# A change to a kernel

A Trainium2 kernel in raw Bass. Each change is traced through the code before it is run; then its result is given, and at the end why.

## The kernel

This version passes the check below.

~~~python
from contextlib import ExitStack
import concourse.bass as bass
from concourse import mybir
F32 = mybir.dt.float32
F32R = mybir.dt.float32r
I32 = mybir.dt.int32
U32 = mybir.dt.uint32
ALU = mybir.AluOpType
ACT = mybir.ActivationFunctionType
def bass_dlrm_tower(nc, ids, dense, tables, small_ids, small_tables, w1_pairs, w1_dense, w2, params, out):
    P = 128
    B, D = dense.shape
    NT = len(tables)
    NL = len(small_tables)
    F = NT + NL + 1
    TILES = B // P
    SLOT = 32
    NS = P // SLOT
    NQ = P // NS
    HALF = (F - 1) // 2
    KP = w1_pairs.shape[0]
    NKP = w1_pairs.shape[1]
    H1 = w1_pairs.shape[2]
    H2 = w2.shape[2]
    J1, J2 = H1 // P, H2 // P
    GF = 4
    groups = [list(range(a, min(a + GF, NT))) for a in range(0, NT, GF)]
    NG = len(groups)
    QC = 8
    NCH = NQ // QC
    QB = 4
    KR = 125
    LK = [tbl.shape[0] // KR for tbl in small_tables]
    LKMAX = max(LK)
    RAW, OH = 3, 8
    assert all(k * KR == tbl.shape[0] for k, tbl in zip(LK, small_tables))
    def onehots_before(i):
        return sum(LK[:i])
    with ExitStack() as ctx:
        def sb(name, shape, dt=F32):
            return ctx.enter_context(nc.sbuf_tensor(name, shape, dt))
        def psum(name, shape):
            return ctx.enter_context(nc.psum_tensor(name, shape, F32))
        def sem(name):
            return ctx.enter_context(nc.semaphore(name))
        ids_sb = sb("ids_sb", [P, TILES, NT], I32)
        x_sb = sb("x_sb", [P, TILES, D])
        rows = sb("rows", [P, 2, NT, D])
        small_ids_sb = sb("small_ids_sb", [P, RAW, B], I32)
        table_sb = sb("table_sb", [P, RAW, LKMAX, D])
        table_hi = sb("table_hi", [P, 2, LKMAX, D], F32R)
        table_lo = sb("table_lo", [P, 2, LKMAX, D], F32R)
        onehot = sb("onehot", [P, OH, B], F32R)
        row_no_i = sb("row_no_i", [P, len(set(LK)), LKMAX], I32)
        row_no = sb("row_no", [P, len(set(LK)), LKMAX])
        ident = sb("ident", [P, P])
        featT = sb("featT", [P, TILES, NQ, NS, SLOT])
        xT = sb("xT", [P, TILES, P])
        gram = sb("gram", [P, 2, NQ, F])
        gramT = sb("gramT", [P, 2, F + HALF, SLOT])
        pairs = sb("pairs", [P, 2, F, HALF])
        pairsT = sb("pairsT", [P, 2, NKP, P])
        w1p_sb = sb("w1p_sb", [P, NKP, H1])
        w1d_sb = sb("w1d_sb", [P, 2, H1])
        w1x = sb("w1x", [P, H1])
        w2_sb = sb("w2_sb", [P, J1, H2])
        par_sb = sb("par_sb", [P, J1 + J2 + J2])
        h1T = sb("h1T", [P, 2, J1, P])
        h2T = sb("h2T", [P, 2, J2, P])
        y_sb = sb("y_sb", [1, P, TILES])
        tr_ps = psum("tr_ps", [P, 2, GF, P])
        gram_ps = psum("gram_ps", [P, 2, 2, 512])
        mlp_ps = psum("mlp_ps", [P, 2, 512])
        ids_in, x_in, w1p_in, w1d_in, w2_in, par_in = map(sem, (
            "ids_in", "x_in", "w1p_in", "w1d_in", "w2_in", "par_in"))
        rows_in = [[sem(f"rows_in_{t}_{g}") for g in range(NG)] for t in range(TILES)]
        ident_zero, ident_ready, pad_zero = sem("ident_zero"), sem("ident_ready"), sem("pad_zero")
        w1x_ready = sem("w1x_ready")
        table_in = [sem(f"table_in_{i}") for i in range(NL)]
        small_ids_in = [sem(f"small_ids_in_{i}") for i in range(NL)]
        iota_done, row_no_ready = sem("iota_done"), sem("row_no_ready")
        hi_ready, lo_ready, onehot_made = sem("hi_ready"), sem("lo_ready"), sem("onehot_made")
        onehot_used, lookup_stored = sem("onehot_used"), sem("lookup_stored")
        tr_done = sem("tr_done")
        dense_slot, tr_stored = sem("dense_slot"), sem("tr_stored")
        gram_done = sem("gram_done")
        diag_act, diag_dve = sem("diag_act"), sem("diag_dve")
        gramT_ready, pairs_ready = sem("gramT_ready"), sem("pairs_ready")
        pairsT_done, pairsT_ready = sem("pairsT_done"), sem("pairsT_ready")
        h1_done, h1_ready = sem("h1_done"), sem("h1_ready")
        h2_done, h2_ready = sem("h2_done"), sem("h2_ready")
        y_done, y_ready, y_out = sem("y_done"), sem("y_ready"), sem("y_out")
        LAST = TILES - 1
        def h1_block(t, j):
            if t == LAST:
                return (tr_ps[:, 0, 0, :], tr_ps[:, 1, 0, :], gram_ps[:, 0, 0, 0:P], gram_ps[:, 0, 1, 0:P])[j]
            return mlp_ps[:, j % 2, (j // 2) * P:(j // 2 + 1) * P]
        def turn(t, g):
            return 1 + t * NG + g
        block = ctx.enter_context(nc.Block())
        @block.sync
        def _(sp):
            def small_table(i):
                if i >= RAW:
                    sp.wait_ge(onehot_made, onehots_before(i - RAW + 1))
                src = small_tables[i].rearrange("(p k) d -> p k d", p=KR)
                for part in (slice(0, KR // 16 * 16), slice(KR // 16 * 16, KR)):
                    sp.dma_start(table_sb[part, i % RAW, 0:LK[i], :], src[part]).then_inc(table_in[i], 16)
                every = bass.AP(small_ids.tensor, small_ids[i:i + 1, :].offset, [[0, P], [1, B]])
                sp.dma_start(small_ids_sb[:, i % RAW, :], every).then_inc(small_ids_in[i], 16)
            sp.dma_start(ids_sb[:, :, :], ids.rearrange("(p t) f -> p t f", t=TILES)).then_inc(ids_in, 16)
            small_table(0)
            sp.dma_start(x_sb[:, :, :], dense.rearrange("(p t) d -> p t d", t=TILES)).then_inc(x_in, 16)
            for i in range(1, NL):
                small_table(i)
            sp.dma_start(par_sb[:, :], params).then_inc(par_in, 16)
            sp.dma_start(w1d_sb[:, :, :], w1_dense).then_inc(w1d_in, 16)
            sp.dma_start(w1p_sb[0:KP, :, :], w1_pairs).then_inc(w1p_in, 16)
            sp.dma_start(w2_sb[:, :, :], w2).then_inc(w2_in, 16)
            sp.wait_ge(y_ready, TILES)
            sp.dma_start(out.rearrange("(a p t) o -> a p (t o)", a=1, t=TILES), y_sb[:, :, :]).then_inc(y_out, 16)
            sp.wait_ge(y_out, 16)
        @block.gpsimd
        def _(pool):
            nc.gpsimd.memset(ident[:, :], 0.0).then_inc(ident_zero, 1)
            pool.wait_ge(ident_zero, 1)
            nc.gpsimd.affine_select(out=ident[:, :], in_=ident[:, :], compare_op=ALU.not_equal, fill=1.0,
                                    base=0, pattern=[[-1, P]], channel_multiplier=1).then_inc(ident_ready, 1)
            for m, n in enumerate(sorted(set(LK))):
                last = nc.gpsimd.iota(row_no_i[:, m, :], pattern=[[1, LKMAX]], base=0, channel_multiplier=n)
            last.then_inc(iota_done, 1)
            pool.wait_ge(ids_in, 16)
            for t in range(TILES):
                for g, fs in enumerate(groups):
                    if t >= 2:
                        pool.wait_ge(tr_done, turn(t - 2, g) + 1)
                    for f in fs:
                        pool.indirect_dma_start(
                            out=rows[:, t % 2, f, :], out_offset=None, in_=tables[f][:, :],
                            in_offset=bass.IndirectOffsetOnAxis(ap=ids_sb[:, t, f:f + 1].bitcast(U32), axis=0),
                        ).then_inc(rows_in[t][g], 16)
        def store_features(copy, t, g, n):
            fs = groups[g]
            src = tr_ps[:, n % 2, 0:len(fs), :].rearrange("d f (s q) -> d f s q", s=NS)
            dst = featT[:, t, :, :, 1 + fs[0]:2 + fs[-1]].rearrange("d q s f -> d f s q")
            return copy(dst, src)
        def store_diagonal(copy, t, c, s):
            src = gram_ps[SLOT * s:SLOT * (s + 1), (t * NCH + c) % 2, :, 0:QB * NS * F]
            src = src.rearrange("p b (q r g) -> p b q r g", q=QB, r=NS)[:, :, :, s, :]
            dst = gram[SLOT * s:SLOT * (s + 1), t % 2, c * QC:(c + 1) * QC, :]
            return copy(dst.rearrange("p (b q) g -> p b q g", q=QB), src)
        @block.scalar
        def _(act):
            def features(t, g):
                n = turn(t, g)
                act.wait_ge(tr_done, n + 1)
                store_features(nc.scalar.copy, t, g, n).then_inc(tr_stored, 1)
            def diagonals(t, c):
                act.wait_ge(gram_done, t * NCH + c + 1)
                if c == 0 and t >= 2:
                    act.wait_ge(gramT_ready, t - 1)
                for s in (0, 1):
                    last = store_diagonal(nc.scalar.copy, t, c, s)
                last.then_inc(diag_act, 1)
            def hidden1(t):
                if t >= 2:
                    act.wait_ge(h2_done, J2 * (t - 1))
                for j in range(J1):
                    act.wait_ge(h1_done, t * J1 + j + 1)
                    nc.scalar.activation(h1T[:, t % 2, j, :], h1_block(t, j), ACT.Relu,
                                         bias=par_sb[:, j:j + 1]).then_inc(h1_ready, 1)
            def hidden2(t):
                if t >= 2:
                    act.wait_ge(y_done, t - 1)
                for j in range(J2):
                    act.wait_ge(h2_done, t * J2 + j + 1)
                    nc.scalar.activation(h2T[:, t % 2, j, :], mlp_ps[:, j, 0:P], ACT.Relu,
                                         bias=par_sb[:, J1 + j:J1 + j + 1]).then_inc(h2_ready, 1)
            def result(t):
                act.wait_ge(y_done, t + 1)
                nc.scalar.copy(y_sb[0:1, :, t], mlp_ps[0:1, 0, 0:P]).then_inc(y_ready, 1)
            def high_part(i):
                act.wait_ge(table_in[i], 32)
                if i >= 2:
                    act.wait_ge(onehot_used, onehots_before(i - 1))
                nc.scalar.copy(table_hi[0:KR, i % 2, 0:LK[i], :],
                               table_sb[0:KR, i % RAW, 0:LK[i], :]).then_inc(hi_ready, 1)
            def store_lookup(i):
                act.wait_ge(onehot_used, onehots_before(i + 1))
                dst = featT[:, :, :, :, 1 + NT + i].rearrange("d t q s -> d t s q")
                src = gram_ps[:, i % 2, 0, :].rearrange("d (t s q) -> d t s q", t=TILES, s=NS)
                nc.scalar.copy(dst, src).then_inc(lookup_stored, 1)
            high_part(0)
            act.wait_ge(tr_done, 1)
            act.wait_ge(dense_slot, 1)
            nc.scalar.copy(xT[:, :, :], tr_ps[:, 0, :, :]).then_inc(tr_stored, 1)
            for i in range(NL):
                if i + 1 < NL:
                    high_part(i + 1)
                store_lookup(i)
                features(i // NG, i % NG)
            for g in range(NG):
                if turn(0, g) > NL:
                    features(0, g)
            act.wait_ge(par_in, 16)
            for t in range(TILES):
                for c in range(NCH):
                    diagonals(t, c)
                    if t >= 1:
                        if c == 1:
                            hidden1(t - 1)
                        if c == 2:
                            hidden2(t - 1)
                        if c == 3:
                            result(t - 1)
                if t + 1 < TILES:
                    for g in range(NG):
                        if turn(t + 1, g) > NL:
                            features(t + 1, g)
            hidden1(LAST)
            hidden2(LAST)
            result(LAST)
        @block.vector
        def _(dve):
            def diagonals(t, c):
                dve.wait_ge(gram_done, t * NCH + c + 1)
                for s in (2, 3):
                    last = store_diagonal(nc.vector.tensor_copy, t, c, s)
                last.then_inc(diag_dve, 1)
            def arrange_pairs(t):
                dve.wait_ge(diag_dve, NCH * (t + 1))
                dve.wait_ge(diag_act, NCH * (t + 1))
                src = gram[:, t % 2, :, :].rearrange("p q g -> p g q")
                nc.vector.transpose(gramT[:, t % 2, 0:F, :], src)
                nc.vector.transpose(gramT[:, t % 2, F:F + HALF, :], src[:, 0:HALF, :]).then_inc(gramT_ready, 1)
                dve.wait_ge(gramT_ready, t + 1)
                if t >= 2:
                    dve.wait_ge(pairsT_done, t - 1)
                flat = gramT[:, t % 2, :, :].rearrange("p g f -> p (g f)")
                diag = bass.AP(flat.tensor, flat.offset + SLOT, [list(flat.ap[0]), [SLOT + 1, F], [SLOT, HALF]])
                nc.vector.tensor_copy(pairs[:, t % 2, :, :], diag).then_inc(pairs_ready, 1)
            def pairs_turned(t):
                dve.wait_ge(pairsT_done, t + 1)
                if t >= 2:
                    dve.wait_ge(h1_done, J1 * (t - 1))
                nc.vector.tensor_copy(pairsT[0:KP, t % 2, :, :],
                                      mlp_ps[0:KP, 1, 0:NKP * P].rearrange("p (c b) -> p c b", c=NKP)
                                      ).then_inc(pairsT_ready, 1)
            def low_part(i):
                dve.wait_ge(hi_ready, i + 1)
                if i >= 2:
                    dve.wait_ge(onehot_used, onehots_before(i - 1))
                nc.vector.tensor_tensor(table_lo[0:KR, i % 2, 0:LK[i], :], table_sb[0:KR, i % RAW, 0:LK[i], :],
                                        table_hi[0:KR, i % 2, 0:LK[i], :].bitcast(F32),
                                        ALU.subtract).then_inc(lo_ready, 1)
            def onehots(i):
                dve.wait_ge(small_ids_in[i], 16)
                kind = sorted(set(LK)).index(LK[i])
                for k in range(LK[i]):
                    n = onehots_before(i) + k
                    if n >= OH:
                        dve.wait_ge(onehot_used, n - OH + 1)
                    nc.vector.tensor_scalar(onehot[0:KR, n % OH, :], small_ids_sb[0:KR, i % RAW, :],
                                            row_no[0:KR, kind, k:k + 1], None,
                                            ALU.is_equal).then_inc(onehot_made, 1)
            nc.vector.memset(featT[:, :, :, :, F:SLOT], 0.0).then_inc(pad_zero, 1)
            dve.wait_ge(iota_done, 1)
            nc.vector.tensor_copy(row_no[:, :, :], row_no_i[:, :, :]).then_inc(row_no_ready, 1)
            dve.wait_ge(row_no_ready, 1)
            dve.wait_ge(tr_done, 1)
            nc.vector.tensor_copy(featT[:, :, :, :, 0].rearrange("d t q s -> d t s q"),
                                  tr_ps[:, 0, :, :].rearrange("d t (s q) -> d t s q", s=NS)).then_inc(dense_slot, 1)
            for i in range(NL):
                low_part(i)
                onehots(i)
            dve.wait_ge(w1d_in, 16)
            nc.vector.tensor_tensor(w1x[:, :], w1d_sb[:, 0, :], w1d_sb[:, 1, :], ALU.add).then_inc(w1x_ready, 1)
            for t in range(TILES):
                for c in range(NCH):
                    diagonals(t, c)
                    if t >= 1 and c == 0:
                        pairs_turned(t - 1)
                arrange_pairs(t)
            pairs_turned(LAST)
        @block.tensor
        def _(pe):
            def turn_features(t, g):
                n = turn(t, g)
                pe.wait_ge(rows_in[t][g], 16 * len(groups[g]))
                if n >= 2:
                    pe.wait_ge(tr_stored, n - 1)
                for i, f in enumerate(groups[g]):
                    last = nc.tensor.transpose(tr_ps[:, n % 2, i, :], rows[:, t % 2, f, :], ident[:, :])
                last.then_inc(tr_done, 1)
            def gram_chunk(t, c):
                m = t * NCH + c
                if m >= 2:
                    pe.wait_ge(diag_act, m - 1)
                    pe.wait_ge(diag_dve, m - 1)
                for i in range(QC):
                    q = c * QC + i
                    four = featT[:, t, q, :, :]
                    dst = gram_ps[:, m % 2, i // QB, (i % QB) * NS * F:(i % QB + 1) * NS * F]
                    last = nc.tensor.matmul(dst.rearrange("p (s f) -> p s f", s=NS),
                                            four.rearrange("d s f -> d (s f)"), four[:, :, 0:F],
                                            start=True, stop=True)
                last.then_inc(gram_done, 1)
            def turn_pairs(t):
                pe.wait_ge(pairs_ready, t + 1)
                if t >= 1:
                    pe.wait_ge(h2_ready, J2 * t)
                flat = pairs[:, t % 2, :, :].rearrange("p f k -> p (f k)")
                for c in range(NKP):
                    last = nc.tensor.transpose(mlp_ps[0:KP, 1, c * P:(c + 1) * P], flat[:, c * KP:(c + 1) * KP],
                                               ident[:, :])
                last.then_inc(pairsT_done, 1)
            def layer1_dense(t, j):
                nc.tensor.matmul(h1_block(t, j), w1x[:, j * P:(j + 1) * P], xT[:, t, :], start=True, stop=False)
            def layer1(t):
                pe.wait_ge(pairsT_ready, t + 1)
                if 1 <= t < LAST:
                    pe.wait_ge(y_ready, t)
                for j in range(J1):
                    if t < LAST:
                        if j >= 2:
                            pe.wait_ge(h1_ready, t * J1 + j - 1)
                        layer1_dense(t, j)
                    for c in range(NKP):
                        last = nc.tensor.matmul(h1_block(t, j), w1p_sb[0:KP, c, j * P:(j + 1) * P],
                                                pairsT[0:KP, t % 2, c, :], start=False, stop=(c == NKP - 1))
                    last.then_inc(h1_done, 1)
            def layer2_product(t, j, c):
                last = nc.tensor.matmul(mlp_ps[:, j, 0:P], w2_sb[:, c, j * P:(j + 1) * P],
                                        h1T[:, t % 2, c, :], start=(c == 0), stop=(c == J1 - 1))
                if c == J1 - 1:
                    last.then_inc(h2_done, 1)
            def layer2(t):
                for j in range(J2):
                    pe.wait_ge(h1_ready, t * J1 + J1 - 1 + j)
                    for c in range(J1):
                        if j == 0 and c == J1 - 1:
                            pe.wait_ge(h1_ready, (t + 1) * J1)
                        layer2_product(t, j, c)
            def layer2_last(t):
                pe.wait_ge(y_ready, t)
                for c in range(J1):
                    pe.wait_ge(h1_ready, t * J1 + c + 1)
                    for j in range(J2):
                        layer2_product(t, j, c)
            def layer3(t):
                for c in range(J2):
                    pe.wait_ge(h2_ready, t * J2 + c + 1)
                    last = nc.tensor.matmul(mlp_ps[0:1, 0, 0:P], par_sb[:, J1 + J2 + c:J1 + J2 + c + 1],
                                            h2T[:, t % 2, c, :], start=(c == 0), stop=(c == J2 - 1))
                last.then_inc(y_done, 1)
            def lookup(i):
                if i >= 2:
                    pe.wait_ge(lookup_stored, i - 1)
                pe.wait_ge(lo_ready, i + 1)
                for k in range(LK[i]):
                    n = onehots_before(i) + k
                    pe.wait_ge(onehot_made, n + 1)
                    nc.tensor.matmul(gram_ps[:, i % 2, 0, :], table_hi[0:KR, i % 2, k, :], onehot[0:KR, n % OH, :],
                                     start=(k == 0), stop=False)
                    nc.tensor.matmul(gram_ps[:, i % 2, 0, :], table_lo[0:KR, i % 2, k, :], onehot[0:KR, n % OH, :],
                                     start=False, stop=(k == LK[i] - 1)).then_inc(onehot_used, 1)
            pe.wait_ge(ident_ready, 1)
            pe.wait_ge(x_in, 16)
            for t in range(TILES):
                last = nc.tensor.transpose(tr_ps[:, 0, t, :], x_sb[:, t, :], ident[:, :])
            last.then_inc(tr_done, 1)
            for i in range(NL):
                lookup(i)
                turn_features(i // NG, i % NG)
            for g in range(NG):
                if turn(0, g) > NL:
                    turn_features(0, g)
            pe.wait_ge(pad_zero, 1)
            pe.wait_ge(lookup_stored, NL)
            pe.wait_ge(w1x_ready, 1)
            pe.wait_ge(w1p_in, 16)
            pe.wait_ge(w2_in, 16)
            pe.wait_ge(par_in, 16)
            for t in range(TILES):
                pe.wait_ge(tr_stored, turn(t, NG - 1) + 1)
                for c in range(NCH):
                    gram_chunk(t, c)
                    if t >= 1:
                        if c == 0:
                            turn_pairs(t - 1)
                        if c == 1:
                            layer1(t - 1)
                        if c == 2:
                            layer2(t - 1)
                        if c == 3:
                            layer3(t - 1)
                if t + 1 < TILES:
                    for g in range(NG):
                        if turn(t + 1, g) > NL:
                            turn_features(t + 1, g)
            pe.wait_ge(diag_act, NCH * TILES - 1)
            pe.wait_ge(diag_dve, NCH * TILES - 1)
            for j in range(J1):
                layer1_dense(LAST, j)
            turn_pairs(LAST)
            layer1(LAST)
            layer2_last(LAST)
            layer3(LAST)
def kernel(**inputs):
    import numpy as np
    import concourse.bacc as bacc
    from concourse.bass_utils import run_bass_kernel_spmd
    P = 128
    NT = 26
    SMALL = 7
    F = NT + 1
    HALF = (F - 1) // 2
    D = inputs["r_dense_features"].shape[1]
    w1 = np.asarray(inputs["W_top1"])
    H1 = w1.shape[1]
    H2 = inputs["W_top2"].shape[1]
    by_size = sorted(range(NT), key=lambda f: inputs[f"tbl_{f}"].shape[0])
    small, large = sorted(by_size[:SMALL]), sorted(by_size[SMALL:])
    slots = [0] + [1 + f for f in large + small]
    place = np.zeros((F, F), np.int64)
    iu, ju = np.triu_indices(F, k=1)
    place[iu, ju] = place[ju, iu] = D + np.arange(len(iu))
    order = np.array([place[slots[f], slots[(f + k) % F]] for f in range(F) for k in range(1, HALF + 1)])
    KP = F * HALF // 3
    w1_pairs = w1[order].reshape(3, KP, H1).transpose(1, 0, 2)
    w1_dense = np.stack([w1[0:D], w1[D + len(iu):]], axis=1)
    w2 = np.asarray(inputs["W_top2"]).reshape(-1, P, H2).transpose(1, 0, 2)
    params = np.concatenate([np.asarray(inputs[k]).reshape(-1, P).T for k in ("b_top1", "b_top2", "W_top3")], axis=1)
    ids = np.asarray(inputs["ids"])
    B = ids.shape[0]
    small_ids = ids[:, small].reshape(P, B // P, SMALL).transpose(2, 1, 0).reshape(SMALL, B)
    data = {"ids": ids[:, large], "small_ids": small_ids, "dense": inputs["r_dense_features"], "w1_pairs": w1_pairs,
            "w1_dense": w1_dense, "w2": w2, "params": params}
    data.update({f"tbl_{i}": inputs[f"tbl_{i}"] for i in range(NT)})
    nc = bacc.Bacc("TRN2", target_bir_lowering=False, num_devices=1)
    arrays, aps = {}, {}
    for name, a in data.items():
        a = np.ascontiguousarray(a)
        arrays[f"in_{name}"] = a
        aps[name] = nc.dram_tensor(f"in_{name}", a.shape, mybir.dt.from_np(a.dtype), kind="ExternalInput").ap()
    out = nc.dram_tensor("out_y", (B, 1), F32, kind="ExternalOutput").ap()
    bass_dlrm_tower(nc, aps["ids"], aps["dense"], [aps[f"tbl_{i}"] for i in large],
                    aps["small_ids"], [aps[f"tbl_{i}"] for i in small], aps["w1_pairs"], aps["w1_dense"], aps["w2"], aps["params"], out)
    r = run_bass_kernel_spmd(nc, [arrays], core_ids=[0])
    return r.results[0]["out_y"]
~~~

## The check

Each version is built for the chip and then run in the instruction-level simulator with its race detector on. The run must end, and the outputs must be finite and agree with the reference within bounds. A version can fail by a data race, a semaphore race, a deadlock, NaN or inf, wrong values, a read of memory that it has not written, or a refusal by the build. The simulator fills memory that was never written with NaN and refuses most reads of bytes that still belong to an earlier tile. The race detector takes semaphore waits and drains, with what follows from them, as order. Queue order serves between TensorE's matmuls and transposes, except in the row-tile case below; on another engine it does not order a compute instruction's write after an earlier compute instruction's read, whatever the distance. It also counts as data races, when nothing orders them, two engines on one PSUM bank and 32-partition quadrant, reads included; two matmuls from different row tiles of one tiling mode into one bank and quadrant; and two Pool instructions in which different Q7 cores both read or both write the same 16 partitions, the cores being counted from each operand's start partition. A wait on an engine's compute instruction covers its earlier compute instructions. Most reads of SBUF or PSUM bytes last written under another tensor's name are refused, padding included.

## Change 1, to the kernel above

~~~diff
--- before.py
+++ after.py
@@ -33,6 +33,7 @@
     LK = [tbl.shape[0] // KR for tbl in small_tables]
     LKMAX = max(LK)
     RAW, OH = 3, 8
+    assert LK[0] <= OH
     assert all(k * KR == tbl.shape[0] for k, tbl in zip(LK, small_tables))
     def onehots_before(i):
         return sum(LK[:i])
@@ -82,7 +83,7 @@
         hi_ready, lo_ready, onehot_made = sem("hi_ready"), sem("lo_ready"), sem("onehot_made")
         onehot_used, lookup_stored = sem("onehot_used"), sem("lookup_stored")
         tr_done = sem("tr_done")
-        dense_slot, tr_stored = sem("dense_slot"), sem("tr_stored")
+        tr_stored = sem("tr_stored")
         gram_done = sem("gram_done")
         diag_act, diag_dve = sem("diag_act"), sem("diag_dve")
         gramT_ready, pairs_ready = sem("gramT_ready"), sem("pairs_ready")
@@ -91,6 +92,7 @@
         h2_done, h2_ready = sem("h2_done"), sem("h2_ready")
         y_done, y_ready, y_out = sem("y_done"), sem("y_ready"), sem("y_out")
         LAST = TILES - 1
+        BEFORE_PAIRS = 2
         def h1_block(t, j):
             if t == LAST:
                 return (tr_ps[:, 0, 0, :], tr_ps[:, 1, 0, :], gram_ps[:, 0, 0, 0:P], gram_ps[:, 0, 1, 0:P])[j]
@@ -102,16 +104,18 @@
         def _(sp):
             def small_table(i):
                 if i >= RAW:
+                    sp.wait_ge(lo_ready, i - RAW + 1)
                     sp.wait_ge(onehot_made, onehots_before(i - RAW + 1))
+                every = bass.AP(small_ids.tensor, small_ids[i:i + 1, :].offset, [[0, P], [1, B]])
+                sp.dma_start(small_ids_sb[:, i % RAW, :], every).then_inc(small_ids_in[i], 16)
                 src = small_tables[i].rearrange("(p k) d -> p k d", p=KR)
                 for part in (slice(0, KR // 16 * 16), slice(KR // 16 * 16, KR)):
                     sp.dma_start(table_sb[part, i % RAW, 0:LK[i], :], src[part]).then_inc(table_in[i], 16)
-                every = bass.AP(small_ids.tensor, small_ids[i:i + 1, :].offset, [[0, P], [1, B]])
-                sp.dma_start(small_ids_sb[:, i % RAW, :], every).then_inc(small_ids_in[i], 16)
             sp.dma_start(ids_sb[:, :, :], ids.rearrange("(p t) f -> p t f", t=TILES)).then_inc(ids_in, 16)
             small_table(0)
+            small_table(1)
             sp.dma_start(x_sb[:, :, :], dense.rearrange("(p t) d -> p t d", t=TILES)).then_inc(x_in, 16)
-            for i in range(1, NL):
+            for i in range(2, NL):
                 small_table(i)
             sp.dma_start(par_sb[:, :], params).then_inc(par_in, 16)
             sp.dma_start(w1d_sb[:, :, :], w1_dense).then_inc(w1d_in, 16)
@@ -191,13 +195,15 @@
                 src = gram_ps[:, i % 2, 0, :].rearrange("d (t s q) -> d t s q", t=TILES, s=NS)
                 nc.scalar.copy(dst, src).then_inc(lookup_stored, 1)
             high_part(0)
-            act.wait_ge(tr_done, 1)
-            act.wait_ge(dense_slot, 1)
-            nc.scalar.copy(xT[:, :, :], tr_ps[:, 0, :, :]).then_inc(tr_stored, 1)
             for i in range(NL):
                 if i + 1 < NL:
                     high_part(i + 1)
                 store_lookup(i)
+                if i == 0:
+                    act.wait_ge(tr_done, 1)
+                    nc.scalar.copy(featT[:, :, :, :, 0].rearrange("d t q s -> d t s q"),
+                                   tr_ps[:, 0, :, :].rearrange("d t (s q) -> d t s q", s=NS))
+                    nc.scalar.copy(xT[:, :, :], tr_ps[:, 0, :, :]).then_inc(tr_stored, 1)
                 features(i // NG, i % NG)
             for g in range(NG):
                 if turn(0, g) > NL:
@@ -206,17 +212,14 @@
             for t in range(TILES):
                 for c in range(NCH):
                     diagonals(t, c)
-                    if t >= 1:
-                        if c == 1:
-                            hidden1(t - 1)
-                        if c == 2:
-                            hidden2(t - 1)
-                        if c == 3:
-                            result(t - 1)
-                if t + 1 < TILES:
-                    for g in range(NG):
-                        if turn(t + 1, g) > NL:
-                            features(t + 1, g)
+                for g in range(NG if t < LAST else 0):
+                    if turn(t + 1, g) > NL:
+                        features(t + 1, g)
+                    if g == BEFORE_PAIRS + 1:
+                        hidden1(t)
+                if t < LAST:
+                    hidden2(t)
+                    result(t)
             hidden1(LAST)
             hidden2(LAST)
             result(LAST)
@@ -267,10 +270,9 @@
             dve.wait_ge(iota_done, 1)
             nc.vector.tensor_copy(row_no[:, :, :], row_no_i[:, :, :]).then_inc(row_no_ready, 1)
             dve.wait_ge(row_no_ready, 1)
-            dve.wait_ge(tr_done, 1)
-            nc.vector.tensor_copy(featT[:, :, :, :, 0].rearrange("d t q s -> d t s q"),
-                                  tr_ps[:, 0, :, :].rearrange("d t (s q) -> d t s q", s=NS)).then_inc(dense_slot, 1)
-            for i in range(NL):
+            onehots(0)
+            low_part(0)
+            for i in range(1, NL):
                 low_part(i)
                 onehots(i)
             dve.wait_ge(w1d_in, 16)
@@ -278,10 +280,8 @@
             for t in range(TILES):
                 for c in range(NCH):
                     diagonals(t, c)
-                    if t >= 1 and c == 0:
-                        pairs_turned(t - 1)
                 arrange_pairs(t)
-            pairs_turned(LAST)
+                pairs_turned(t)
         @block.tensor
         def _(pe):
             def turn_features(t, g):
@@ -356,21 +356,29 @@
             def lookup(i):
                 if i >= 2:
                     pe.wait_ge(lookup_stored, i - 1)
+                pe.wait_ge(hi_ready, i + 1)
+                bank = gram_ps[:, i % 2, 0, :]
+                def product(part, k, n, **group):
+                    return nc.tensor.matmul(bank, part[0:KR, i % 2, k, :], onehot[0:KR, n % OH, :], **group)
+                if i == 0:
+                    for k in range(LK[0]):
+                        pe.wait_ge(onehot_made, k + 1)
+                        product(table_hi, k, k, start=(k == 0), stop=False)
                 pe.wait_ge(lo_ready, i + 1)
                 for k in range(LK[i]):
                     n = onehots_before(i) + k
-                    pe.wait_ge(onehot_made, n + 1)
-                    nc.tensor.matmul(gram_ps[:, i % 2, 0, :], table_hi[0:KR, i % 2, k, :], onehot[0:KR, n % OH, :],
-                                     start=(k == 0), stop=False)
-                    nc.tensor.matmul(gram_ps[:, i % 2, 0, :], table_lo[0:KR, i % 2, k, :], onehot[0:KR, n % OH, :],
-                                     start=False, stop=(k == LK[i] - 1)).then_inc(onehot_used, 1)
-            pe.wait_ge(ident_ready, 1)
-            pe.wait_ge(x_in, 16)
-            for t in range(TILES):
-                last = nc.tensor.transpose(tr_ps[:, 0, t, :], x_sb[:, t, :], ident[:, :])
-            last.then_inc(tr_done, 1)
+                    if i > 0:
+                        pe.wait_ge(onehot_made, n + 1)
+                        product(table_hi, k, n, start=(k == 0), stop=False)
+                    product(table_lo, k, n, start=False, stop=(k == LK[i] - 1)).then_inc(onehot_used, 1)
             for i in range(NL):
                 lookup(i)
+                if i == 0:
+                    pe.wait_ge(ident_ready, 1)
+                    pe.wait_ge(x_in, 16)
+                    for t in range(TILES):
+                        last = nc.tensor.transpose(tr_ps[:, 0, t, :], x_sb[:, t, :], ident[:, :])
+                    last.then_inc(tr_done, 1)
                 turn_features(i // NG, i % NG)
             for g in range(NG):
                 if turn(0, g) > NL:
@@ -385,19 +393,16 @@
                 pe.wait_ge(tr_stored, turn(t, NG - 1) + 1)
                 for c in range(NCH):
                     gram_chunk(t, c)
-                    if t >= 1:
-                        if c == 0:
-                            turn_pairs(t - 1)
-                        if c == 1:
-                            layer1(t - 1)
-                        if c == 2:
-                            layer2(t - 1)
-                        if c == 3:
-                            layer3(t - 1)
-                if t + 1 < TILES:
-                    for g in range(NG):
-                        if turn(t + 1, g) > NL:
-                            turn_features(t + 1, g)
+                for g in range(NG if t < LAST else 0):
+                    if turn(t + 1, g) > NL:
+                        turn_features(t + 1, g)
+                    if g == BEFORE_PAIRS:
+                        turn_pairs(t)
+                    if g == BEFORE_PAIRS + 1:
+                        layer1(t)
+                if t < LAST:
+                    layer2(t)
+                    layer3(t)
             pe.wait_ge(diag_act, NCH * TILES - 1)
             pe.wait_ge(diag_dve, NCH * TILES - 1)
             for j in range(J1):
~~~

### Trace

1. Hunks in order. An assert on `LK[0]`. `dense_slot` goes, `BEFORE_PAIRS = 2` comes. SP: a `lo_ready` wait is added, the ids DMA moves ahead of the table DMAs, and table 1 moves ahead of x. ACT start: both copies out of `tr_ps` bank 0 now run after `store_lookup(0)`. ACT main loop: hidden1, hidden2 and result of tile t move behind the diagonals of t. DVE: `onehots(0)` runs before `low_part(0)`, the dense copy is gone, and `pairs_turned(t)` follows `arrange_pairs(t)`. PE: `lookup(0)` is split into all high products and then all low ones, x transposes come after it, turn_pairs and layer1 move into the feature loop, and layer2/3 move behind it.

2. Sizes. `gram_ps[:, i % 2, 0, :]` viewed as t s q gives 512 = TILES*128, so TILES=4 and B=512. NT=19, NL=7, F=27, HALF=13, NG=5, NCH=4, KP=117, NKP=3. The four-entry tuple in `h1_block` fits J1=4, and `mlp_ps[:, j, ...]` fits J2=2. PSUM: tr_ps has 2 banks, gram_ps 4, mlp_ps 2; no allocation changes.

3. Does `assert LK[0] <= OH` hold? The table sizes are not printed. If LK[0] exceeded 8, `onehots(0)` at n=8 would wait for `onehot_used` 1, which comes only after `low_part(0)`; the assert turns that case into a refusal. SBUF without the tables totals about 160 KB and tables take 3584*LKMAX bytes, so LKMAX is at most about 14. A value of 9 to 14 for LK[0] cannot be excluded from the printed lines, but nothing points to it.

4. SP slot reuse. small_table(3) overwrites slot 0. Table readers are `high_part(0)` and `low_part(0)`. With the DVE swap, `onehot_made` no longer covers `low_part(0)`. The new `sp.wait_ge(lo_ready, i - RAW + 1)` gives lo_ready>=1, and low_part had waited for hi_ready 1, so both readers are covered. The ids slot is covered by onehot_made>=LK[0]. For i=6: lo_ready>=4 and onehot_made>=onehots_before(4), which are table 3's readers. The ids DMA, now first, is behind both waits.

5. Startup deadlock? SP issues ids, tables 0 and 1, x and table 2 with no wait. ACT: high_part(0), high_part(1) (no onehot_used wait), then store_lookup(0) needs onehot_used>=LK[0]. DVE: iota, row_no, onehots(0) with no slot wait for n<8, then low_part(0) after hi_ready 1. PE: hi_ready 1, onehot_made 1..LK[0], lo_ready 1, then the low products. No cycle. DVE's old `tr_done` wait is gone, and nothing left on DVE reads `tr_ps`.

6. Accumulation of lookup 0. The first high product is `start=(k == 0)`, and everything after has start=False in the same bank, ending with the low product's stop at k=LK[0]-1. No other matmul enters gram_ps bank [0,0] between. Each partial sum adds once. For i>0 the high then low order is as before.

7. Operands of those products. `table_hi` is read after `pe.wait_ge(hi_ready, i + 1)`. `onehot` slot k is read twice, the second time without a new wait, but the first pass had waited onehot_made k+1. Reuse at n=8 waits onehot_used>=1, attached to low product 0, which sits behind all high products in the PE queue. high_part(2) overwriting table_hi slot 0 waits onehot_used>=LK[0]. Both reads are covered.

8. x transposes write `tr_ps[:, 0, t, :]` after ident_ready and x_in, then tr_done=1. ACT waits tr_done 1, copies into featT column 0, then xT with `tr_stored` 1. An increment on the second copy covers the earlier one, so tr_stored also covers featT column 0. turn_features(0,0) is n=1 in bank 1; n=2 in bank 0 waits tr_stored>=1. DVE no longer reads bank 0, so losing dense_slot exposes nothing. The ACT copy's destination has partition plus three dims, fp32 in SBUF, the form store_lookup uses. DVE's memset covers columns 27..31 only.

9. Lookups i=1..6 alternate with turns 2..7. PE lookup(2) waits lookup_stored 1; lookup(3) waits 2. ACT emits store_lookup(i) before features of turn i+1. PE order matches: lookup, x, turn. DVE low_part(2) needs onehot_used through table 0. SP small_table(4) needs lo_ready 2 and table 1's onehots, which need only lookup(0) and lookup(1). Progress everywhere.

10. Main loop t=0. PE: chunks m=0..3, m=2 waiting diag 1. Turns 6 and 7 are skipped. Turn 8 waits tr_stored 7; turn_pairs(0) waits pairs_ready 1; turn 9 waits tr_stored 8; layer1(0); turn 10 waits tr_stored 9; layer2, layer3. ACT: diagonals, turn 8, turn 9, hidden1(0), turn 10, hidden2, result. layer1 at j=2 waits h1_ready 1; hidden1 is reached once turn 9 is transposed, which precedes layer1. Besides its rows, turn 10 waits only for turn 8's store. DVE: arrange_pairs(0), then pairs_turned(0) waits pairsT_done 1, which turn_pairs supplies without needing later DVE work. No cycle.

11. Could t=1 or t=2 jam? t=1: PE turns 11,12,13, pairs, 14, layer1, 15; ACT turns 11..14, hidden1(1), 15. Turn 11 waits tr_stored 10, turn 15 waits 14. layer1(1) waits y_ready 1; ACT result(0) ran before diagonals(1,0). gram_chunk(1,0), m=4, waits diag 3 only. Rows for t=3 wait tr_done of turns 6..10, all earlier. t=2 has the same shape with turns 16..20, and ACT's gramT_ready>=1 is long met.

12. mlp_ps banks. turn_pairs(t) writes bank 1: `h2_ready` J2*t covers hidden2(t-1). DVE reads it; layer1 waits pairsT_ready t+1. Bank 0 in layer1(t) follows y_ready t, covering result(t-1). Within layer1, block 2 (bank 0) waits for block 0's read, block 3 for block 1's. layer2 j=0 waits h1_ready 4t+3, j=1 4t+4. layer3 in bank 0 waits h2_ready 2t+1, while ACT may read only bank 1. No shared bank at once.

13. DVE write after read, where queue order does not serve. Transposes of t overwrite gramT[t%2], read by the copy of t-2. pairs_turned(t-2) waited pairsT_done t-1, whose PE waited pairs_ready t-1, so that copy has finished. gram[t%2] is guarded by the gramT_ready wait on both engines, pairs by pairsT_done t-1, pairsT by h1_done 4(t-1).

14. Last tile. The range is empty at t=3. PE waits 15 diagonals, so gram_ps[:,0] (m=14) is read; tr_stored 21 freed tr_ps. turn_pairs(3) waits h2_ready 6, layer2_last y_ready 3. ACT had run hidden2(2) and result(2) before diagonals(3,0). DVE's pairs_turned(3) is now inside the loop, once. xT is complete since tr_stored 1. All 28 semaphore stages count once per tile.

15. Weighing: the riskiest new access is the SP refill of table slot 0 after the DVE swap, closed by `sp.wait_ge(lo_ready, i - RAW + 1)`. Next is bank 1 of mlp_ps, closed by the h2_ready and pairsT_ready waits. The only open point is the unseen LK[0]. The forecast is a pass.

Verdict before the run: it passes the check (chance of passing: 92 in 100).

### Result

The version passed the check.

## Why change 1 passed

A near version failed with a data race:

~~~text
RaceCondition: Single-core race (core 0)
WRITE(table_sb) without proper synchronization with prior op READ(table_sb) which is DVE instruction #11, but this WRITE is only synchronized with DVE instructions through #10. The current op is SDMA packets on HWDGE queue of SP (qSPDynamicHW) engines 0,1,2,3,4,5,6,7,8,9,10,11,12,13,14,15 (#12 on engine 0).
Prior Instruction I-538 : DVE TensorTensor wait:S[hi_ready]>=1 out=[dt.float32r@table_lo_set:[[2048, 125], [1, 1024]]] in=[dt.float32@table_sb_set:[[3072, 125], [1, 1024]], dt.float32@table_hi_set:[[2048, 125], [1, 1024]]] op=AluOpType.subtract  update:S[lo_ready]++1
[cut]
~~~

From that version to this one:

~~~diff
--- before.py
+++ after.py
@@ -105,4 +105,5 @@
             def small_table(i):
                 if i >= RAW:
+                    sp.wait_ge(lo_ready, i - RAW + 1)
                     sp.wait_ge(onehot_made, onehots_before(i - RAW + 1))
                 every = bass.AP(small_ids.tensor, small_ids[i:i + 1, :].offset, [[0, P], [1, B]])
~~~

The easiest place to break is the refill of `table_sb` slot 0 by `small_table(3)`. Before the change, `low_part(0)` stood ahead of `onehots(0)` on DVE, so SP's wait `sp.wait_ge(onehot_made, onehots_before(i - RAW + 1))` also covered that subtraction. The change swaps them: `onehots(0)`, then `low_part(0)`. Now `onehot_made` can reach table 0's count while the subtraction still reads the slot.

The added `sp.wait_ge(lo_ready, i - RAW + 1)` restores the order. At i=3 it demands `lo_ready` 1, which rises on the subtraction itself. Since that instruction waited for `hi_ready` 1, `high_part(0)` is covered too.

The near version lacks only this line, and its message names the pair: the SP DMA's write against DVE #11, `TensorTensor`, updating `lo_ready`. The numbers fit. The shapes give 1024 elements for table 0, so with D=128 `LK[0]` is 8; memset, the `row_no` copy and eight one-hots are DVE #1 to #10, and the subtraction is #11. Deciding rule, from the stated check and the message: a wait on an engine's compute instruction covers that instruction and the engine's earlier compute instructions, never a later one.

On a chip. No chip run of this version is shown, and a pass in the simulator leaves that open.

The trace in hindsight. The forecast was right. Step 4 decided it: it saw that the swap uncovers `low_part(0)` and closed this with the `lo_ready` wait. The doubt left open in step 3, whether LK[0] could be "9 to 14", rested on unprinted table sizes; the message's 1024 elements over D=128 give 8, equal to `OH`, so the assert holds.

Step 14 is false in "All 28 semaphore stages count once per tile". `gram_done` rises by NCH=4 per tile, `h1_done` by 4, `h2_done` by 2, and the lookup semaphores are not per tile. The forecast did not rest on it.

To carry over. When two steps on one engine are swapped, recheck every other engine's wait on the step that used to come last: a DMA that refills a buffer after another engine's compute instructions have read it needs a wait that covers the last such reader in the new order.
